# A change to a kernel

A Trainium2 kernel in raw Bass. Each change is traced through the code before it is run; then its result is given, and at the end why.

## The inputs

From the reference program:

~~~python
kernel_name = 'mk_seq_preln_d2_jaxref_r8_53b847'
~~~

The reference program's inputs, by name, type and shape:

~~~text
L0_attn_x: float32 [4, 1024, 128]
L0_attn_W_kv: float32 [128, 32]
L0_attn_g_kv: float32 [32]
L0_attn_W_kdec: float32 [32, 128]
L0_attn_W_vdec: float32 [32, 128]
L0_attn_W_q: float32 [128, 64]
L0_attn_W_qdec: float32 [64, 128]
L0_attn_W_krope: float32 [128, 512]
L0_attn_W_qrope: float32 [64, 512]
L0_attn_W_o: float32 [128, 128]
L0_ffn_router_w: float32 [128, 8]
L0_ffn_router_b: float32 [8]
L0_ffn_w1: float32 [8, 128, 1024]
L0_ffn_w2: float32 [8, 512, 128]
L1_attn_Wqkv: float32 [384, 128]
L1_attn_bqkv: float32 [384]
L1_attn_Wout: float32 [128, 128]
L1_attn_bout: float32 [128]
L1_attn_Wgate: float32 [128, 128]
L1_attn_bgate: float32 [128]
L1_attn_pos_bias: float32 [38, 16]
L1_ffn_ln_gamma: float32 [128]
L1_ffn_ln_beta: float32 [128]
L1_ffn_abel_w: float32 [128, 128]
L1_ffn_abel_b: float32 [128]
L1_ffn_moe_gate_w: float32 [128, 8]
L1_ffn_moe_gate_b: float32 [8]
L1_ffn_ew1: float32 [8, 128, 256]
L1_ffn_eb1: float32 [8, 256]
L1_ffn_ew2: float32 [8, 256, 128]
L1_ffn_eb2: float32 [8, 128]
L1_ffn_gens: float32 [3, 128, 128]
L1_ffn_gc_w: float32 [256, 1]
L1_ffn_gc_b: float32 [1]
~~~

## The kernel

This version passes the check below. Parts that the changes do not touch are left out, as marked.

~~~python
import numpy as np
import concourse.bass as bass
from concourse import mybir
from collections import namedtuple
from contextlib import ExitStack
F32 = mybir.dt.float32
F32R = mybir.dt.float32r
BF16 = mybir.dt.bfloat16
U32 = mybir.dt.uint32
ALU = mybir.AluOpType
ACT = mybir.ActivationFunctionType
AX = mybir.AxisListType
B, T, D = 4, 1024, 128
NT = B * T // 128
# ... lines 15 to 17 left out
SCALE1 = float(8 ** -0.5)
FAR = (48, 64, 96, 128, 192)
WAY = 192
NE = NT + 7
class Lane:
    def __init__(self, eng, own):
        self.eng, self.own, self.n, self.met, self.stage = eng, own, 0, {}, 0
    def wait_ge(self, sem, n):
        n += sem.base
        if n > self.met.get(sem.h.name, 0):
            self.met[sem.h.name] = n
            self.eng.wait_ge(sem.h, n)
    def then(self, ins):
        self.n += 1
        ins.then_inc(self.own.h, 1)
        self.wait_ge(self.own, self.n)
Signal = namedtuple("Signal", "h base")
Work = namedtuple("Work", "kind n at slot before")
class Order:
    def __init__(self, slots):
        self.slots, self.log, self.count, self.items = slots, {r: [] for r in slots}, {}, []
    def add(self, kind, *at, ring=None):
        n = self.count[kind] = self.count.get(kind, 0) + 1
        slot = before = None
        if ring:
            log, size = self.log[ring], self.slots[ring]
            slot, before = len(log) % size, log[-size] if len(log) >= size else None
            log.append((kind, n))
        w = Work(kind, n, at, slot, before)
        self.items.append(w)
        return w
def run_beside(main, side, late, ratio):
    k = -float(late)
    alive = True
    for _ in main:
        k += 1.0
        while alive and k >= ratio:
            k -= ratio
            try:
                next(side)
# ... lines 58 to 61 left out
def all_of(*parts):
    for part in parts:
        for _ in part:
            pass
class Program:
    def __init__(self, nc, ctx, a, out):
        self.nc, self.ctx, self.a, self.out = nc, ctx, a, out
        self.sems = {}
# ... lines 70 to 76 stand in the diff
        self.mv = self.sb(ctx, "mv", [128, 8, 2])
        self.rs = self.sb(ctx, "rs", [128, 8])
        self.half = self.sb(ctx, "half", [128, 8])
        self.barriers = 0
    def sem(self, name):
        if name not in self.sems:
            self.sems[name] = Signal(self.ctx.enter_context(self.nc.semaphore(name)), 0)
        return self.sems[name]
    def again(self, name, old, value):
        self.sems[name] = Signal(self.sem(old).h, self.sem(old).base + value)
    def follow(self, kind, old):
        self.again("pe_" + kind, "pe_" + old, self.order.count[old])
        self.again("rd_" + kind, "rd_" + old, self.order.count[old])
    def made(self, kind):
        return self.sem("pe_" + kind)
    def done(self, kind):
        return self.sem("rd_" + kind)
    def sb(self, st, name, shape, dt=F32):
        return st.enter_context(self.nc.sbuf_tensor(name, shape, dt))
def ln_stats(p, dve, ve, src, n):
    for i in range(n):
        ins = ve.bn_stats(p.stats[:, i, :], src[:, i, :])
# ... lines 99 to 101 left out
        ins = ve.bn_aggr(p.mv[:, i, :], p.stats[:, i, :])
    ins.then_inc(p.sem("v_mean").h, 1)
def ln_rstd(p, pool, ge, w, eps, n):
    pool.wait_ge(p.sem("v_mean"), w.n)
    pool.then(ge.tensor_scalar(p.rs[:, 0:n], p.mv[:, 0:n, 1], eps, 1.0, ALU.add, ALU.mult))
    ge.tensor_tensor(p.rs[:, 0:n], p.rs[:, 0:n], p.half[:, 0:n], ALU.pow).then_inc(p.sem("g_rstd").h, 1)
def ln_apply(p, ve, dst, src, some):
    for i in some:
        ins = ve.tensor_scalar(dst[:, i, :], src[:, i, :], p.mv[:, i, 0:1], p.rs[:, i:i + 1], ALU.subtract, ALU.mult)
# ... lines 111 to 114 left out
def turn_over(te, p, dst, src, n):
    for i in range(n):
        ins = te.transpose(dst[:, 128 * i:128 * i + 128], src[:, i, :], p.ident[:])
    return ins
# ... lines 119 to 126 left out
    for later, kind in enumerate(("rope", "spin", "high", "low")):
        at = 12 + 4 * n + later
        TURNS.setdefault((at // 12, at % 12), []).append((kind, name, i))
class Attn0:
    names = ("wkd", "wvd", "wo0")
    def __init__(self, p, st):
        def sb(name, shape, dt=F32):
            return p.sb(st, name, shape, dt)
        self.tA, self.tB = sb("tA", [128, 2, 512]), sb("tB", [128, 2, 512])
        self.xn = self.tA[:].rearrange("p h (n d) -> p (h n) d", d=128)
# ... lines 137 to 141 left out
        self.later = sb("later", [128, 512])
        self.xnT = sb("xnT", [128, T])
# ... lines 144 to 148 left out
        self.V = [sb(f"V{i}", [128, 8, 16, 9]) for i in range(2)]
        self.P = [sb(f"P{i}", [128, 2, 512]) for i in range(NP0)]
        self.mx, self.first, self.mT = sb("mx", [128, 2, 8]), sb("first", [128, 2, 4]), sb("mT", [16, 128], F32R)
        self.oT, self.rec, self.osum = sb("oT", [128, 512]), sb("rec", [128, 4, 2]), sb("osum", [128, 4, 2, 9])
        self.at, self.aT = sb("at", [128, 8, 128]), sb("aT", [128, 512])
        self.items = self.order(p.order)
    def order(self, o):
        start = len(o.items)
        pend, tails = [], []
# ... lines 158 to 163 left out
        def flush():
            two = (pend.pop(0), pend.pop(0))
# ... lines 166 to 169 left out
        def tail(u, qh):
            o.add("ao", u, qh)
            yield
            o.add("oT", u, qh, ring="S")
            if u % 8 == 7 and qh == 1:
                for k in range(2):
                    yield
                    o.add("aT", u // 8, k, ring="S")
                    yield
                    o.add("wo", u // 8, k, ring="S")
# ... lines 180 to 224 left out
    return (k.P[4], k.P[5]) if w.n in (2, 4) else (k.tA, k.tB)
def attn0_sync(p, k, sp, ye):
# ... lines 227 to 233 left out
    for u in range(NU):
# ... lines 235 to 237 left out
        for name, tiles, high in (("cq", k.Q, 0), ("ck", k.K, 1)):
# ... lines 239 to 244 left out
            for h in range(2):
                r, q = 16 * (2 * u % 8 + h), 8 * (2 * u % 16 + h)
                rope, content = k.RH[name][r:r + 16].bitcast(F32), k.CH[name][q:q + 8].bitcast(F32)
                for at, many, src in ((64, 2, rope[:, high]), (96, 1, content[:, high:high + 1]), (104, 2, content),
                                      (0, 4, rope.rearrange("p a b t -> p (a b) t"))):
                    rows = dst[at:at + many * src.shape[0], h, :].bitcast(F32)
                    ye.dma_start(rows, src).then_inc(p.sem(f"d_q{u % 4}").h, 16)
CONSTS0, WEIGHTS0 = 16 * 4, 16 * 8
def attn0_tensor(p, k, pe, te):
    S, A, W = p.S, p.A, k.W
    for w in k.items:
# ... lines 256 to 273 left out
        elif w.kind in ("cq", "ck"):
# ... lines 275 to 280 left out
            weight, src = (k.wqd, k.xnT) if w.kind == "cq" else (W["wkd"], k.kvT)
# ... lines 282 to 322 left out
        elif w.kind == "pv":
            u, qh, two = w.at
# ... lines 325 to 345 left out
        elif w.kind == "aT":
            b, half = w.at
# ... lines 348 to 356 left out
    S, a = p.S, p.a
    se.dma_start(p.ident[:], a["ident"]).then_inc(p.sem("d_id").h, 16)
# ... lines 359 to 391 left out
        elif w.kind in ("cq", "ck"):
# ... lines 393 to 422 left out
def attn0_vector(p, k, dve, ve):
    S, x = p.S, p.x
    ve.memset(k.later[:, 0:384], 0.0)
    for A in p.A:
# ... lines 427 to 430 left out
    for w in k.items:
# ... lines 432 to 460 left out
        elif w.kind in ("cq", "ck"):
# ... lines 462 to 468 left out
        elif w.kind == "rope":
# ... lines 470 to 480 left out
            src = S[s][:].rearrange("p (h k) -> p h k", h=2)
# ... lines 482 to 500 left out
                ve.tensor_reduce(k.first[:, :, qt - 4], S[s][:].rearrange("p (h k) -> p h k", h=2), AX.X, ALU.max).then_inc(p.done("mx").h, 1)
# ... lines 502 to 534 left out
        elif w.kind == "wo":
            b, half = w.at
            xb = x[:, 8 * b + 4 * half:8 * b + 4 * half + 4, :].rearrange("p n d -> p (n d)")
            dve.wait_ge(p.made("wo"), w.n)
            ve.tensor_tensor(xb, xb, S[s][:, 0:512], ALU.add).then_inc(p.done("wo").h, 1)
def attn0_gpsimd(p, k, pool, ge):
    pool.then(ge.memset(p.half[:], -0.5))
    ge.memset(k.kvT[:], 0.0).then_inc(p.sem("g_kvT0").h, 1)
    for V in k.V:
# ... lines 544 to 548 left out
    for w in k.items:
# ... lines 550 to 566 left out
        elif w.kind == "st" and diagonal(w):
            u, qh, kb, c = w.at
            P, start = k.P[(w.n - 1) % NP0], 0 if kb < 2 else c
# ... lines 570 to 586 left out
        def sb(name, shape, dt=F32):
            return p.sb(st, name, shape, dt)
        self.wt = {n: sb(n, [128, 128]) for n in ("uq", "uk", "uv", "uw", "ug", "uo", "bo")}
        self.bias, self.ms, self.bq = sb("bias1", [128, 4]), sb("ms", [128, 5]), sb("bq", [128, 5])
        self.near, self.far = sb("near", [128, 2, 1024]), sb("far", [128, 3, 80])
        self.blk = sb("blk", [128, 16])
        self.share, self.posi, self.yg = sb("share", [128, 32]), sb("posi", [128, 32], U32), sb("yg", [128, 8, 128])
class Ffn0:
    def __init__(self, p, st):
        def sb(name, shape, dt=F32):
            return p.sb(st, name, shape, dt)
# ... lines 598 to 605 left out
        self.xn = sb("xn0", [128, 32, RW0])
        self.xT = [sb(f"xT0{i}", [128, 1024]) for i in range(2)]
        self.lg, self.m8, self.ex = (sb(n, [128, 8, 8]) for n in ("lg", "m8", "ex"))
# ... lines 609 to 611 left out
        self.tot, self.sc = sb("tot", [128, 256]), [sb(f"scn{i}", [128, 256]) for i in range(2)]
# ... lines 613 to 623 left out
    def order(self, o):
# ... lines 625 to 691 left out
def ffn0_tensor(p, k, pe, te):
    S, A = p.S, p.A
# ... lines 694 to 766 left out
def ffn0_scalar(p, k, act, se):
    S, A = p.S, p.A
    for w in k.items:
        s = w.slot
        if w.kind == "xT0":
# ... lines 772 to 775 left out
            se.activation(k.xT[c % 2][:], S[s][:], ACT.Copy).then_inc(p.done("xT0").h, 1)
# ... lines 777 to 781 left out
        elif w.kind == "turn":
            act.wait_ge(p.made("turn"), w.n)
            if w.n > NH:
                act.wait_ge(p.made("up"), w.n - NH)
            se.activation(k.xgT[(w.n - 1) % NH][:], A[s][:, 0:128], ACT.Copy).then_inc(p.done("turn").h, 1)
        elif w.kind == "up":
            act.wait_ge(p.made("up"), w.n)
            if w.n > 2:
                act.wait_ge(p.done("up"), w.n - 2)
            se.activation(k.th[(w.n - 1) % 2][:], S[s][:, 0:512], ACT.Tanh, scale=0.5).then_inc(p.sem("a_tanh").h, 1)
        elif w.kind == "across":
            act.wait_ge(p.made("across"), w.n)
            if w.n > 2:
                act.wait_ge(p.made("down"), w.n - 2)
            se.activation(k.hT[(w.n - 1) % 2][:], S[s][:, 0:512], ACT.Copy).then_inc(p.done("across").h, 1)
# ... lines 797 to 828 left out
def ffn0_vector(p, k, one, dve, ve):
    S, A, x = p.S, p.A, p.x
    for w in k.items:
        s = w.slot
        if w.kind == "ln1":
            c = w.at[0]
            dve.wait_ge(p.done("wo"), 2 * (c + 1))
# ... lines 836 to 843 left out
        elif w.kind == "ln4":
            c = w.at[0]
            ln_apply(p, ve, k.xn[:, 8 * c:8 * c + 8, 0:128], x[:, 8 * c:8 * c + 8, :], range(4, 8)).then_inc(p.sem("v_xn").h, 1)
        elif w.kind == "lg":
            dve.wait_ge(p.made("lg"), w.n)
            ve.tensor_tensor(k.lg[:], S[s][:, 0:64].rearrange("p (n e) -> p n e", e=8),
                             k.small["rb"][:, None, :].broadcast_to([128, 8, 8]), ALU.add).then_inc(p.done("lg").h, 1)
            dve.wait_ge(p.done("lg"), w.n)
# ... lines 852 to 873 left out
        elif w.kind == "gT":
            dve.wait_ge(p.made("gT"), 1)
            ve.tensor_copy(flat(k.GT), S[s][:, 0:384]).then_inc(p.done("gT").h, 1)
# ... lines 877 to 888 left out
        elif w.kind == "sq":
            n = w.at[0]
            f, ft, f2, ft2 = k.F[n % 2], k.FT[n % 2], k.F[1 - n % 2], k.FT[1 - n % 2]
            dve.wait_ge(p.made("sq"), w.n)
            if w.n == 1:
                dve.wait_ge(p.done("fT"), 1)
            else:
                dve.wait_ge(p.done("sq"), w.n - 1)
            ve.scalar_tensor_tensor(flat(f2), flat(f), 2.0, S[s][:, 0:384], ALU.mult, ALU.add)
            ve.scalar_tensor_tensor(flat(ft2), flat(ft), 2.0, S[s][:, 512:896], ALU.mult, ALU.add).then_inc(p.done("sq").h, 1)
        elif w.kind == "R":
            f, ft = k.F[SQ % 2], k.FT[SQ % 2]
            dve.wait_ge(p.done("sq"), SQ)
# ... lines 902 to 909 left out
        elif w.kind == "up":
# ... lines 911 to 913 left out
            if w.n > NH:
                dve.wait_ge(p.made("across"), w.n - NH)
            ve.tensor_tensor(k.hh[t % NH][:], k.uu[q][:], S[s][:, 512:1024], ALU.mult).then_inc(p.done("up").h, 1)
        elif w.kind == "down":
            t = w.at[0]
            dve.wait_ge(p.made("down"), w.n)
            if t >= 4:
                dve.wait_ge(p.sem(f"d_ys{t % 4}"), 16 * (t // 4))
            ve.tensor_copy(k.yo[t % 4][:], A[s][:, 0:128]).then_inc(p.done("down").h, 1)
    ve.tensor_scalar(one.share[:], one.share[:], 0.5, None, ALU.mult).then_inc(p.sem("v_share").h, 1)
def ffn0_gpsimd(p, k, one, pool, ge):
    ge.memset(k.xn[:, :, 128:RW0], 0.0).then_inc(p.sem("g_ids").h, 1)
    pool.wait_ge(p.sem("d_r0"), 16 * 10)
    pool.wait_ge(p.sem("g_ids"), 1)
    ge.tensor_copy(k.xn[:, :, 128], k.small["idn"][:]).then_inc(p.sem("g_ids").h, 1)
# ... lines 929 to 934 left out
    for n in range(NT):
        ge.indirect_dma_start(k.xs, bass.IndirectOffsetOnAxis(one.posi[:, n:n + 1], 0), k.xn[:, n, :], None).then_inc(p.sem("d_sc0").h, 16)
    pool.wait_ge(p.sem("d_a1"), LOADS1)
    pool.then(ge.tensor_scalar(one.bias[:, 0:1], one.bias[:, 0:1], 0.5, 1.0, ALU.mult, ALU.mult))
    for t in range(NE):
# ... lines 940 to 944 left out
        pool.wait_ge(p.done("down"), t + 1)
        ge.indirect_dma_start(k.ys, bass.IndirectOffsetOnAxis(k.id[t % 4][:, 0:1], 0), k.yo[t % 4][:], None,
                              bounds_check=B * T - 1, oob_is_err=False).then_inc(p.sem(f"d_ys{t % 4}").h, 16)
    for i in range(4):
# ... lines 949 to 954 stand in the diff
            return p.sb(st, name, shape, dt)
        def two(name, shape):
            return [sb(f"{name}{i}", shape) for i in range(2)]
        self.xn, self.xT = sb("xn1", [128, 4, 128]), sb("xT1", [128, WAY + T])
        self.kT, self.Qm, self.q = two("kT", [128, WAY + 512]), two("Qm", [128, 4, 512]), two("qf", [128, 512])
        self.gT, self.vt = [sb(f"gT{i}", [128, 512]) for i in range(3)], sb("vt", [128, 10, 128])
# ... lines 961 to 1021 stand in the diff
    ys = f0.ys.rearrange("(c p r) d -> c p (r d)", c=NCH, p=128)
    def load(c):
# ... lines 1024 to 1027 left out
    for c in range(NCH):
        if c + 2 < NCH:
            sp.wait_ge(p.sem("v_add"), 4 * c + 4)
            load(c + 2)
        sp.wait_ge(p.done("vt"), c + 1)
        if c > 1:
            sp.wait_ge(p.sem("g_lt"), 4 * (c - 1))
        for n, o in enumerate(FAR):
            a, w = o % 128, 2 + 4 * (c % 2) - o // 128
            ye.dma_start(k.Vo[c % 2][a:128, n, :, :], k.vt[0:128 - a, w:w + 4, :]).then_inc(p.sem(f"d_vo{c % 2}").h, 16)
# ... lines 1038 to 1086 stand in the diff
                if turn == 0:
                    pe.wait_ge(p.sem("pe_sc0"), 2 * w.n)
            ins.then_inc(p.made("sc").h, 1)
        elif w.kind == "lo":
# ... lines 1091 to 1182 stand in the diff
    for w in k.items:
        s = w.slot
        if w.kind == "add":
# ... lines 1186 to 1188 left out
            ve.scalar_tensor_tensor(x[:, n, :], one.yg[:, n % 8, :], one.share[:, n:n + 1], x[:, n, :], ALU.mult, ALU.add).then_inc(p.sem("v_add").h, 1)
        elif w.kind == "ln1":
# ... lines 1191 to 1193 left out
        elif w.kind == "ln2":
            ln_mean(p, dve, ve, 4)
        elif w.kind == "ln3":
            c = w.at[0]
            dve.wait_ge(p.sem("v_mean"), w.n)
            dve.wait_ge(p.sem("g_rstd"), w.n)
# ... lines 1200 to 1233 stand in the diff
            ve.tensor_tensor(sc[:], sc[:], mx[:, :, None].broadcast_to([128, 16, 69]), ALU.subtract).then_inc(p.sem("v_sub").h, 1)
# ... lines 1235 to 1249 stand in the diff
            ve.tensor_tensor(k.at[c % 2][:, i, :].rearrange("p (h d) -> p h d", d=8), num,
                             k.rec[:, :, None].broadcast_to([128, 16, 8]), ALU.mult).then_inc(p.done("av").h, 1)
        elif w.kind == "aT1":
            c = w.at[0]
            dve.wait_ge(p.made("aT1"), w.n)
# ... lines 1255 to 1279 stand in the diff
            ge.tensor_tensor(xc, xc, one.wt["bo"][:, None, :].broadcast_to([128, 4, 128]), ALU.add).then_inc(p.sem("g_bo").h, 1)
        elif w.kind == "pd":
# ... lines 1282 to 1288 stand in the diff
            for n, o in enumerate(FAR):
# ... lines 1290 to 1296 stand in the diff
            pool.wait_ge(p.sem(f"d_vo{c % 2}"), VO_LOADS * (c // 2 + 1))
# ... lines 1298 to 1310 stand in the diff
G, NC1 = 4, 8
class Ffn1:
    loads = ("cols", "mw", "mb", "iota", "aw", "ones1", "abr", "tri", "one", "base", "first", "idt", "gca", "gcb", "thr", "upto", "tix1", "t128", "pads")
    def __init__(self, p, st):
        def sb(name, shape, dt=F32):
            return p.sb(st, name, shape, dt)
        def two(name, shape, dt=F32):
            return [sb(f"{name}{i}", shape, dt) for i in range(2)]
# ... lines 1319 to 1330 left out
        self.lg, self.m8 = sb("lg1", [128, G, 8]), sb("m81", [128, G, 8])
# ... lines 1332 to 1342 left out
        self.xT = [sb(f"xqT{i}", [128, 128]) for i in range(4)]
# ... lines 1344 to 1352 left out
    def order(self, o):
        start = len(o.items)
        self.slot = {}
        def step(c):
            new, mid, old = c + 2 < NC1, 0 <= c + 1 < NC1, c >= 0
# ... lines 1358 to 1435 left out
def ffn1_tensor(p, k, pe, te):
    S, A = p.S, p.A
    for w in k.items:
        s = w.slot
        free_slot(p, pe, w)
        if w.kind == "nT":
            c = w.at[0]
            pe.wait_ge(p.sem("v_n2"), c + 1)
            turn_over(te, p, S[s], k.n2[c % 4][0][:, :, 0:128], G).then_inc(p.made("nT").h, 1)
# ... lines 1445 to 1475 left out
        elif w.kind == "turn1":
            t = w.at[0]
            pe.wait_ge(p.sem(f"d_xh{t % NX1}"), 16 * (t // NX1 + 1))
            te.transpose(S[s][:, 0:128], k.xg[t % NX1][:, 0:128], p.ident[:]).then_inc(p.made("turn1").h, 1)
# ... lines 1480 to 1496 left out
    S = p.S
# ... lines 1498 to 1574 left out
def ffn1_vector(p, k, dve, ve):
    S, A, x = p.S, p.A, p.x
    sm = k.small
    expert = {}
    for pair in k.n2:
# ... lines 1580 to 1583 left out
    for w in k.items:
        s = w.slot
        if w.kind == "ln1":
            c, which = w.at
            if which == 0:
                dve.wait_ge(p.done("wo1"), c + 1)
# ... lines 1590 to 1613 left out
        elif w.kind == "top":
            c = w.at[0]
            dve.wait_ge(p.made("lg1"), c + 1)
            ve.tensor_tensor(k.lg[:], A[k.slot["lg1", c]][:, 0:8 * G].rearrange("p (n e) -> p n e", e=8),
                             sm["mb"][:, None, :].broadcast_to([128, G, 8]), ALU.add).then_inc(p.done("lg1").h, 1)
# ... lines 1619 to 1661 left out
        elif w.kind == "down1":
# ... lines 1663 to 1666 left out
            ve.tensor_tensor(k.yo[t % NY1][:, 0:129], A[s][:, 0:129], k.er[:, bass.ds(expert[t] * 129 + 16 * 129, 129)], ALU.add).then_inc(p.done("down1").h, 1)
# ... lines 1668 to 1720 left out
def program(nc, a, out):
# ... lines 1722 to 1727 left out
    one = Ahead1(p, ones)
    with ExitStack() as st:
        f0 = Ffn0(p, st)
    with ExitStack() as st:
        a1 = Attn1(p, st)
# ... lines 1733 to 1739 stand in the diff
    for i in range(4):
        p.again(f"d_xg{i}", f"d_q{i}", 256 * NU // 4)
    for i in range(2):
# ... lines 1743 to 1747 left out
    p.again("d_xq0", "d_sc0", 16 * NT)
    for new, old, n in (("v_id", "a_near", NT), ("v_w", "a_far", NT), ("v_mo", "v_sub", NT), ("v_sum", "v_far", NT), ("v_out", "g_lt", NT),
                        ("a_y0", "v_gate", NCH), ("a_gate", "g_bo", NCH), ("g_diff", "v_add", NT), ("v_pos", "a_ex", B), ("v_oh", "v_hot", B),
# ... lines 1751 to 1824 left out
def rows(w, n=128):
# ... lines 1826 to 1832 left out
def layout(i):
    d = dict(constants())
    d.update({
# ... lines 1836 to 1844 left out
        "gkv": rows(i["L0_attn_g_kv"].reshape(32, 1)),
    })
    w = i["L1_attn_Wqkv"]
    bq = i["L1_attn_bqkv"].reshape(3, 128)
    bg = i["L1_attn_bgate"]
    back = np.full((16, 256), NEG, np.float32)
    back[:, OFFS] = i["L1_attn_pos_bias"].T
    p = np.arange(128)[:, None]
    o = p % 32 + 32 - np.arange(64)[None, :]
    near = np.where((o >= 0) & (o <= 32), back[:, np.clip(o, 0, 32)], NEG).transpose(1, 0, 2)
# ... lines 1855 to 1861 stand in the diff
        "w1": i["L0_ffn_w1"].transpose(1, 0, 2),
        "w2": i["L0_ffn_w2"].reshape(8, 4, 128, 128).transpose(2, 0, 1, 3),
        "uq": w[0:128].T, "uk": w[128:256].T, "uv": w[256:384].T,
        "uw": w[256:384].T.reshape(128, 8, 2, 8).transpose(0, 2, 1, 3).reshape(128, 128),
        "ug": i["L1_attn_Wgate"].T, "uo": i["L1_attn_Wout"].T,
        "bias1": np.stack([bg, bq[2], bq[0], bq[1]], 1),
        "ms": ms, "blk": (heads[:, None] == np.arange(16)[None, :]).astype(np.float32),
        "near": np.stack([near, edge], 1).reshape(128, 2, 1024).astype(np.float32),
        "far": far.reshape(128, 3, 80).astype(np.float32),
        "bo": spread(i["L1_attn_bout"]),
        "aw": i["L1_ffn_abel_w"],
        "cols": np.stack([np.broadcast_to(i["L1_ffn_gc_b"], (128,)), i["L1_ffn_ln_gamma"], i["L1_ffn_ln_beta"]], 1),
# ... lines 1874 to 1897 left out
~~~

## The check

Each version is built for the chip and then run in the instruction-level simulator with its race detector on. The run must end, and the outputs must be finite and agree with the reference within bounds. A version can fail by a data race, a semaphore race, a deadlock, NaN or inf, wrong values, a read of memory that it has not written, or a refusal by the build. The simulator fills memory that was never written with NaN and refuses most reads of bytes that still belong to an earlier tile. The race detector takes semaphore waits and drains, with what follows from them, as order. Queue order serves between TensorE's matmuls and transposes, except in the row-tile case below; on another engine it does not order a compute instruction's write after an earlier compute instruction's read, whatever the distance. It also counts as data races, when nothing orders them, two engines on one PSUM bank and 32-partition quadrant, reads included; two matmuls from different row tiles of one tiling mode into one bank and quadrant; and two Pool instructions in which different Q7 cores both read or both write the same 16 partitions, the cores being counted from each operand's start partition. A wait on an engine's compute instruction covers its earlier compute instructions. Most reads of SBUF or PSUM bytes last written under another tensor's name are refused, padding included.

## Change 1, to the kernel above

~~~diff
--- before.py
+++ after.py
@@ -70,7 +70,9 @@
         self.full, self.read = {}, {}
         self.S = [ctx.enter_context(nc.psum_tensor(f"S{i}", [128, 1024], F32)) for i in range(3)]
         self.A = [ctx.enter_context(nc.psum_tensor(f"A{i}", [128, 512], F32)) for i in range(2)]
-        self.order = Order({"S": 3, "A": 2})
+        self.order = Order({"S": 3, "A": 2, "C": 1, "P": 1, "L": 1, "V": 1, "X": 2})
+        self.C, self.P, self.L, self.V = self.S[0], self.S[1], self.A[0], self.A[1]
+        self.X = [self.S[2][:, 512 * i:512 * i + 512] for i in range(2)]
         self.x = self.sb(ctx, "x", [128, NT, D])
         self.ident = self.sb(ctx, "ident", [128, 128])
         self.stats = self.sb(ctx, "stats", [128, 8, 6])
@@ -949,6 +951,10 @@
         pool.wait_ge(p.sem(f"d_ys{i}"), 16 * len(range(i, NE, 4)))
 NQ = 4 * B * 2
 NCH = 2 * B
+PLACES = {(0, 0): (("vw", 0, 0),), (0, 1): (("vw", 0, 1),), (0, 2): (("aT1", -2), ("ln3", 1), ("bo", 1)),
+          (1, 0): (("xT1", 1),), (1, 1): (("wo1", -2),), (1, 2): (("k1", 1, 0),),
+          (2, 0): (("k1", 1, 1),), (2, 1): (("qg", 1),), (2, 2): (("qm", 1), ("gg", 1)),
+          (3, 0): (("vt", 1),), (3, 2): (("ln1", 2), ("ln2", 2))}
 class Attn1:
     def __init__(self, p, st):
         def sb(name, shape, dt=F32):
@@ -961,61 +967,51 @@
         self.Vo, self.VB = two("Vo", [128, 5, 4, 128]), two("VB", [128, 16, 8, 18])
         self.prod, self.sc, self.mx = two("prod", [128, 5, 128]), two("sc", [128, 16, 69]), two("mx1", [128, 16])
         self.pr, self.pt = [sb(f"pr{i}", [128, 1024]) for i in range(3)], two("pt", [128, 1024])
-        self.pl = [sb(f"pl{i}", [128, 16, 5]) for i in range(4)]
-        self.lt, self.ls, self.lg = sb("lt", [128, 5, 128]), sb("ls", [128, 2, 128]), two("lgf", [128, 128])
+        self.pl = [sb(f"pl{i}", [128, 16, 5]) for i in range(5)]
+        self.lt, self.ls, self.lg = sb("lt", [128, 5, 128]), sb("ls", [128, 2, 128]), [sb(f"lgf{i}", [128, 128]) for i in range(3)]
         self.den, self.rec, self.num = sb("den", [128, 16]), sb("rec1", [128, 16]), sb("num", [128, 128])
         self.at, self.ga = two("at1", [128, 4, 128]), sb("ga", [128, 512])
         self.items = self.order(p.order)
     def order(self, o):
         start = len(o.items)
-        tails = []
-        def prepare(c):
-            for kind in ("ln1", "ln2"):
-                o.add(kind, c)
-            yield
-            o.add("ln3", c)
-            o.add("xT1", c, ring="S")
-            yield
-            o.add("k1", c, ring="S")
-            o.add("qg", c, ring="S")
-            yield
-            o.add("vt", c, ring="S")
-            o.add("vw", c, ring="S")
-            yield
-        def tail(c):
-            yield
-            o.add("aT1", c, ring="S")
-            yield
-            o.add("wo1", c, ring="S")
+        slotted = ("vw", "aT1", "xT1", "wo1", "k1", "qg", "gg", "vt")
+        def piece(name, *at):
+            o.add(name, *at, ring="X" if name in slotted else None)
+        def place(c, i, spot):
+            for name, later, *half in PLACES.get((i, spot), ()):
+                if 0 <= c + later < NCH:
+                    piece(name, c + later, *half)
         for n in range(8):
             o.add("add", n)
-        all_of(prepare(0))
-        coming = None
+        for name, *at in (("ln1", 0), ("ln2", 0), ("ln3", 0), ("bo", 0), ("xT1", 0), ("ln1", 1), ("ln2", 1), ("k1", 0, 0), ("k1", 0, 1),
+                          ("qg", 0), ("qm", 0), ("gg", 0), ("vt", 0)):
+            piece(name, *at)
         o.add("pd", 0)
-        for t in range(NT + 3):
+        for t in range(NT + 4):
             c, i = t // 4, t % 4
-            if i == 0 and c + 1 < NCH:
-                coming = prepare(c + 1)
-            if t >= 3:
-                o.add("av", t - 3, ring="A")
-                if (t - 3) % 4 == 3:
-                    tails.append(tail((t - 3) // 4))
-            if 0 <= t - 2 < NT:
-                o.add("pt", t - 2, ring="S")
-            if t < NT:
-                o.add("sc", t, ring="S")
-                o.add("lo", t, ring="A")
-            if coming and c + 1 < NCH:
-                next(coming, None)
+            if 0 <= t - 3 < NT:
+                o.add("pt", t - 3, ring="P")
             if t + 1 < NT:
                 o.add("pd", t + 1)
-            if tails and next(tails[0], 0) == 0:
-                tails.pop(0)
-            if t < NT and 4 * (c + 2) + i < NT:
+            if 0 <= t - 1 < NT:
+                o.add("fix", t - 1)
+            place(c, i, 0)
+            if t >= 4:
+                o.add("av", t - 4, ring="V")
+            if t < NT:
+                o.add("sc", t, ring="C")
+            place(c, i, 1)
+            if 0 <= t - 1 < NT:
+                o.add("exp", t - 1)
+            if 0 <= t - 3 < NT:
+                o.add("lt", t - 3)
+            if t < NT:
+                o.add("lo", t, ring="L")
+            if 4 * (c + 2) + i < NT:
                 o.add("add", 4 * (c + 2) + i)
-        while tails:
-            if next(tails[0], 0) == 0:
-                tails.pop(0)
+            place(c, i, 2)
+        piece("aT1", NCH - 1)
+        piece("wo1", NCH - 1)
         return o.items[start:]
 VO_LOADS = 16 * 9
 def attn1_sync(p, k, one, f0, sp, ye):
@@ -1038,49 +1034,49 @@
             if a:
                 ye.dma_start(k.Vo[c % 2][0:a, n, :, :], k.vt[128 - a:128, w - 1:w + 3, :]).then_inc(p.sem(f"d_vo{c % 2}").h, 16)
 def attn1_tensor(p, k, one, pe, te):
-    S, A = p.S, p.A
+    C, P, X, L, V = p.C, p.P, p.X, p.L, p.V
     pe.wait_ge(p.sem("d_a1"), LOADS1)
     for w in k.items:
         s = w.slot
         free_slot(p, pe, w)
         if w.kind == "xT1":
             pe.wait_ge(p.sem("v_xn"), 2 * B + w.n)
-            turn_over(te, p, S[s], k.xn, 4).then_inc(p.made("xT1").h, 1)
+            turn_over(te, p, X[s], k.xn, 4).then_inc(p.made("xT1").h, 1)
         elif w.kind == "k1":
-            at = 512 * (w.at[0] % 2)
-            pe.wait_ge(p.done("xT1"), w.n)
+            at = 512 * (w.at[0] % 2) + 352 * w.at[1]
+            pe.wait_ge(p.done("xT1"), w.at[0] + 1)
             pe.wait_ge(p.sem("v_pads"), 1)
-            for i in range(2):
-                ins = te.matmul(S[s][:, 512 * i:512 * i + 352], one.wt["uk"][:], k.xT[:, at + 352 * i:at + 352 * i + 352], start=True, stop=True)
-            ins.then_inc(p.made("k1").h, 1)
+            te.matmul(X[s][:, 0:352], one.wt["uk"][:], k.xT[:, at:at + 352], start=True, stop=True).then_inc(p.made("k1").h, 1)
         elif w.kind == "qg":
             at = WAY + 512 * (w.at[0] % 2)
-            te.matmul(S[s][:, 0:512], one.wt["uq"][:], k.xT[:, at:at + 512], start=True, stop=True)
-            te.matmul(S[s][:, 512:1024], one.wt["ug"][:], k.xT[:, at:at + 512], start=True, stop=True).then_inc(p.made("qg").h, 1)
+            te.matmul(X[s], one.wt["uq"][:], k.xT[:, at:at + 512], start=True, stop=True).then_inc(p.made("qg").h, 1)
+        elif w.kind == "gg":
+            at = WAY + 512 * (w.at[0] % 2)
+            te.matmul(X[s], one.wt["ug"][:], k.xT[:, at:at + 512], start=True, stop=True).then_inc(p.made("gg").h, 1)
         elif w.kind == "vt":
             at = WAY + 512 * (w.at[0] % 2)
             for i in range(4):
-                ins = te.matmul(S[s][:, 128 * i:128 * i + 128], k.xT[:, at + 128 * i:at + 128 * i + 128], one.wt["uv"][:], start=True, stop=True)
+                ins = te.matmul(X[s][:, 128 * i:128 * i + 128], k.xT[:, at + 128 * i:at + 128 * i + 128], one.wt["uv"][:], start=True, stop=True)
             ins.then_inc(p.made("vt").h, 1)
         elif w.kind == "vw":
             at = WAY - 32 + 512 * (w.at[0] % 2)
-            for i in range(16):
+            for i in range(8 * w.at[1], 8 * w.at[1] + 8):
                 for e in range(2):
-                    ins = te.matmul(S[s][64 * e:64 * e + 64, 64 * i:64 * i + 64], k.xT[:, at + 32 * i:at + 32 * i + 64],
+                    ins = te.matmul(X[s][64 * e:64 * e + 64, 64 * (i % 8):64 * (i % 8) + 64], k.xT[:, at + 32 * i:at + 32 * i + 64],
                                     one.wt["uw"][:, 64 * e:64 * e + 64], start=True, stop=True, tile_position=(0, 64 * e))
             ins.then_inc(p.made("vw").h, 1)
         elif w.kind == "sc":
             t = w.at[0]
             c, i = t // 4, t % 4
-            pe.wait_ge(p.done("k1"), c + 1)
-            pe.wait_ge(p.done("qg"), c + 1)
+            pe.wait_ge(p.done("k1"), 2 * c + 2)
+            pe.wait_ge(p.sem("a_qm"), c + 1)
             for turn in range(2):
                 for j in range(4):
                     for g in (turn, 2 + turn):
                         rows, h = slice(32 * g, 32 * g + 32), 4 * g + j
                         for q in range(4):
                             at = WAY - 32 + 128 * i + 32 * q
-                            ins = te.matmul(S[s][32 * q:32 * q + 32, 64 * h:64 * h + 64], k.Qm[c % 2][rows, j, 128 * i + 32 * q:128 * i + 32 * q + 32],
+                            ins = te.matmul(C[32 * q:32 * q + 32, 64 * h:64 * h + 64], k.Qm[c % 2][rows, j, 128 * i + 32 * q:128 * i + 32 * q + 32],
                                             k.kT[c % 2][rows, at:at + 64], start=True, stop=True, tile_position=(32 * g, 32 * q))
                         if turn == 0 and j == 3:
                             ins.then_inc(p.sem("pe_sc0").h, 1)
@@ -1091,92 +1087,110 @@
             t = w.at[0]
             pe.wait_ge(p.sem("g_prod"), w.n)
             for n in range(5):
-                ins = te.matmul(A[s][:, 16 * n:16 * n + 16], k.prod[t % 2][:, n, :], one.blk[:], start=True, stop=True)
+                ins = te.matmul(L[:, 16 * n:16 * n + 16], k.prod[t % 2][:, n, :], one.blk[:], start=True, stop=True)
             ins.then_inc(p.made("lo").h, 1)
         elif w.kind == "pt":
             t = w.at[0]
             pe.wait_ge(p.sem("a_near"), w.n)
             for i in range(0, 1024, 128):
-                ins = te.transpose(S[s][:, i:i + 128], k.pr[t % 3][:, i:i + 128], p.ident[:])
+                ins = te.transpose(P[:, i:i + 128], k.pr[t % 3][:, i:i + 128], p.ident[:])
             ins.then_inc(p.made("pt").h, 1)
         elif w.kind == "av":
             t = w.at[0]
             c, i = t // 4, t % 4
             pe.wait_ge(p.done("pt"), w.n)
-            pe.wait_ge(p.done("vw"), c + 1)
+            pe.wait_ge(p.done("vw"), 2 * c + 1 + i // 2)
             for pair in range(8):
                 for q in range(4):
-                    ins = te.matmul(A[s][32 * q:32 * q + 32, 18 * pair:18 * pair + 18], k.pt[t % 2][:, 128 * pair + 32 * q:128 * pair + 32 * q + 32],
+                    ins = te.matmul(V[32 * q:32 * q + 32, 18 * pair:18 * pair + 18], k.pt[t % 2][:, 128 * pair + 32 * q:128 * pair + 32 * q + 32],
                                     k.VB[c % 2][:, 4 * i + q, pair, :], start=True, stop=True, tile_position=(0, 32 * q))
             ins.then_inc(p.made("av").h, 1)
         elif w.kind == "aT1":
             c = w.at[0]
             pe.wait_ge(p.done("av"), 4 * c + 4)
-            turn_over(te, p, S[s], k.at[c % 2], 4).then_inc(p.made("aT1").h, 1)
+            turn_over(te, p, X[s], k.at[c % 2], 4).then_inc(p.made("aT1").h, 1)
         elif w.kind == "wo1":
             pe.wait_ge(p.done("aT1"), w.n)
             for j in range(4):
                 c = slice(128 * j, 128 * j + 128)
-                ins = te.matmul(S[s][:, c], k.ga[:, c], one.wt["uo"][:], start=True, stop=True)
+                ins = te.matmul(X[s][:, c], k.ga[:, c], one.wt["uo"][:], start=True, stop=True)
             ins.then_inc(p.made("wo1").h, 1)
 def attn1_scalar(p, k, one, act, se):
-    S = p.S
+    P, X = p.P, p.X
     for w in k.items:
         s = w.slot
         if w.kind == "xT1":
             c = w.at[0]
             act.wait_ge(p.made("xT1"), w.n)
-            if w.n > 1:
-                act.wait_ge(p.made("vw"), w.n - 1)
+            if c:
+                act.wait_ge(p.made("vw"), 2 * c)
             at = WAY + 512 * (c % 2)
-            se.activation(k.xT[:, at:at + 512], S[s][:, 0:512], ACT.Copy).then_inc(p.done("xT1").h, 1)
+            se.activation(k.xT[:, at:at + 512], X[s], ACT.Copy).then_inc(p.done("xT1").h, 1)
         elif w.kind == "k1":
-            c = w.at[0]
+            c, half = w.at
             act.wait_ge(p.made("k1"), w.n)
             act.wait_ge(p.sem("d_a1"), LOADS1)
             if c > 1:
                 act.wait_ge(p.made("sc"), 4 * (c - 1))
                 act.wait_ge(p.sem("g_prod"), 4 * (c - 1))
-            src = S[s][:].rearrange("p (h n) -> p h n", h=2)[:, :, 0:352]
-            se.activation(k.kT[c % 2][:].rearrange("p (h n) -> p h n", h=2), src, ACT.Identity, bias=one.bias[:, 3:4]).then_inc(p.done("k1").h, 1)
+            se.activation(k.kT[c % 2][:, 352 * half:352 * half + 352], X[s][:, 0:352], ACT.Identity, bias=one.bias[:, 3:4]).then_inc(p.done("k1").h, 1)
         elif w.kind == "qg":
             c = w.at[0]
             act.wait_ge(p.made("qg"), w.n)
+            act.wait_ge(p.sem("g_ones1"), 1)
+            if c > 1:
+                act.wait_ge(p.sem("g_prod"), 4 * (c - 1))
+            se.activation(k.q[c % 2][:], X[s], ACT.Identity, bias=one.bq[:, 0:1], scale=one.ms[:, 4:5]).then_inc(p.done("qg").h, 1)
+        elif w.kind == "qm":
+            c = w.at[0]
+            act.wait_ge(p.done("qg"), c + 1)
+            if c > 1:
+                act.wait_ge(p.made("sc"), 4 * (c - 1))
+            for j in range(4):
+                ins = se.activation(k.Qm[c % 2][:, j, :], k.q[c % 2][:], ACT.Identity, scale=one.ms[:, j:j + 1])
+            ins.then_inc(p.sem("a_qm").h, 1)
+        elif w.kind == "gg":
+            c = w.at[0]
+            act.wait_ge(p.made("gg"), w.n)
             act.wait_ge(p.sem("g_ones1"), 1)
             if c > 2:
                 act.wait_ge(p.done("aT1"), c - 2)
-            if c > 1:
-                act.wait_ge(p.made("sc"), 4 * (c - 1))
-                act.wait_ge(p.sem("g_prod"), 4 * (c - 1))
-            for j in range(4):
-                se.activation(k.Qm[c % 2][:, j, :], S[s][:, 0:512], ACT.Identity, bias=one.bq[:, j:j + 1], scale=one.ms[:, j:j + 1])
-            se.activation(k.q[c % 2][:], S[s][:, 0:512], ACT.Identity, bias=one.bq[:, 4:5], scale=one.ms[:, 4:5])
-            se.activation(k.gT[c % 3][:], S[s][:, 512:1024], ACT.Tanh, bias=one.bias[:, 0:1], scale=0.5).then_inc(p.done("qg").h, 1)
+            se.activation(k.gT[c % 3][:], X[s], ACT.Tanh, bias=one.bias[:, 0:1], scale=0.5).then_inc(p.done("gg").h, 1)
         elif w.kind == "vt":
             c = w.at[0]
             at = 2 + 4 * (c % 2)
             act.wait_ge(p.made("vt"), w.n)
             if c:
                 act.wait_ge(p.sem(f"d_vo{(c - 1) % 2}"), VO_LOADS * ((c - 1) // 2 + 1))
-            se.activation(k.vt[:, at:at + 4, :], S[s][:, 0:512].rearrange("p (n d) -> p n d", d=128), ACT.Copy).then_inc(p.done("vt").h, 1)
-        elif w.kind == "sc":
+            se.activation(k.vt[:, at:at + 4, :], X[s].rearrange("p (n d) -> p n d", d=128), ACT.Copy).then_inc(p.done("vt").h, 1)
+        elif w.kind == "vw":
+            c, half = w.at
+            act.wait_ge(p.made("vw"), w.n)
+            act.wait_ge(p.sem("g_ones1"), 1)
+            if c > 1:
+                act.wait_ge(p.made("av"), 4 * (c - 1))
+            for e in range(2):
+                rows = slice(64 * e, 64 * e + 64)
+                ins = se.activation(k.VB[c % 2][rows, 8 * half:8 * half + 8, :, 9 * e:9 * e + 8], X[s][rows, :].rearrange("p (n h d) -> p n h d", n=8, h=8), ACT.Copy)
+            ins.then_inc(p.done("vw").h, 1)
+        elif w.kind == "exp":
             t = w.at[0]
             act.wait_ge(p.sem("v_sub"), w.n)
             if t > 2:
                 act.wait_ge(p.made("pt"), t - 2)
             se.activation(k.pr[t % 3][:].rearrange("p (h n) -> p h n", h=16), k.sc[t % 2][:, :, 0:64], ACT.Exp).then_inc(p.sem("a_near").h, 1)
-            if t > 3:
-                act.wait_ge(p.sem("g_lt"), t - 3)
-                act.wait_ge(p.sem("v_far"), t - 3)
-            se.activation(k.pl[t % 4][:], k.sc[t % 2][:, :, 64:69], ACT.Exp).then_inc(p.sem("a_far").h, 1)
+            if t > 4:
+                act.wait_ge(p.sem("g_lt"), t - 4)
+                act.wait_ge(p.sem("v_far"), t - 4)
+            se.activation(k.pl[t % 5][:], k.sc[t % 2][:, :, 64:69], ACT.Exp).then_inc(p.sem("a_far").h, 1)
         elif w.kind == "pt":
             t = w.at[0]
             act.wait_ge(p.made("pt"), w.n)
             if t > 1:
                 act.wait_ge(p.made("av"), t - 1)
-            se.activation(k.pt[t % 2][:], S[s][:], ACT.Copy).then_inc(p.done("pt").h, 1)
+            se.activation(k.pt[t % 2][:], P[:], ACT.Copy).then_inc(p.done("pt").h, 1)
 def attn1_vector(p, k, one, dve, ve):
-    S, A, x = p.S, p.A, p.x
+    C, X, L, V, x = p.C, p.X, p.L, p.V, p.x
     ve.memset(k.xT[:, 0:WAY], 0.0)
     ve.memset(k.vt[:, 0:2, :], 0.0).then_inc(p.sem("v_pads").h, 1)
     dve.wait_ge(p.sem("d_a1"), LOADS1)
@@ -1200,34 +1214,21 @@
             if c:
                 dve.wait_ge(p.made("xT1"), c)
             ln_apply(p, ve, k.xn, x[:, 4 * c:4 * c + 4, :], range(4)).then_inc(p.sem("v_xn").h, 1)
-        elif w.kind == "qg":
-            c = w.at[0]
-            dve.wait_ge(p.done("qg"), w.n)
+        elif w.kind == "gg":
+            c = w.at[0]
+            dve.wait_ge(p.done("gg"), w.n)
             ve.tensor_scalar(k.gT[c % 3][:], k.gT[c % 3][:], 1.0, 0.5, ALU.add, ALU.mult).then_inc(p.sem("v_gate").h, 1)
-        elif w.kind == "vw":
-            c = w.at[0]
-            dve.wait_ge(p.made("vw"), w.n)
-            dve.wait_ge(p.sem("g_ones1"), 1)
-            if c > 1:
-                dve.wait_ge(p.made("av"), 4 * (c - 1))
-            for e in range(2):
-                rows = slice(64 * e, 64 * e + 64)
-                ins = ve.tensor_copy(k.VB[c % 2][rows, :, :, 9 * e:9 * e + 8], S[s][rows, :].rearrange("p (n h d) -> p n h d", n=16, h=8))
-            ins.then_inc(p.done("vw").h, 1)
-        elif w.kind == "sc":
-            t = w.at[0]
-            sc = k.sc[t % 2]
+        elif w.kind == "fix":
+            t = w.at[0]
+            sc, mx = k.sc[t % 2], k.mx[t % 2]
             dve.wait_ge(p.made("sc"), w.n)
             if t > 1:
                 dve.wait_ge(p.sem("a_far"), t - 1)
             table = one.near[:, 1 if t % 8 == 0 else 0, :].rearrange("p (h n) -> p h n", h=16)
-            ve.tensor_tensor(sc[:, :, 0:64], S[s][:].rearrange("p (h n) -> p h n", h=16), table, ALU.add).then_inc(p.done("sc").h, 1)
-        elif w.kind == "lo":
-            t = w.at[0]
-            sc, mx = k.sc[t % 2], k.mx[t % 2]
+            ve.tensor_tensor(sc[:, :, 0:64], C[:].rearrange("p (h n) -> p h n", h=16), table, ALU.add).then_inc(p.done("sc").h, 1)
             dve.wait_ge(p.made("lo"), w.n)
             table = one.far[:, min(t % 8, 2), :].rearrange("p (h n) -> p h n", h=16)
-            ve.tensor_tensor(sc[:, :, 64:69], A[s][:, 0:80].rearrange("p (n h) -> p h n", h=16), table, ALU.add).then_inc(p.done("lo").h, 1)
+            ve.tensor_tensor(sc[:, :, 64:69], L[:, 0:80].rearrange("p (n h) -> p h n", h=16), table, ALU.add).then_inc(p.done("lo").h, 1)
             dve.wait_ge(p.done("sc"), w.n)
             dve.wait_ge(p.done("lo"), w.n)
             dve.then(ve.tensor_reduce(mx[:], sc[:], AX.X, ALU.max))
@@ -1235,15 +1236,15 @@
         elif w.kind == "av":
             t = w.at[0]
             c, i = t // 4, t % 4
-            o = A[s][:, 0:144].rearrange("p (h d) -> p h d", d=9)
+            o = V[:, 0:144].rearrange("p (h d) -> p h d", d=9)
             dve.wait_ge(p.sem("a_far"), w.n)
-            dve.then(ve.tensor_reduce(k.den[:], k.pl[t % 4][:], AX.X, ALU.add))
+            dve.then(ve.tensor_reduce(k.den[:], k.pl[t % 5][:], AX.X, ALU.add))
             dve.wait_ge(p.made("av"), w.n)
             dve.then(ve.tensor_tensor(k.den[:], k.den[:], o[:, :, 8], ALU.add))
             ve.reciprocal(k.rec[:], k.den[:]).then_inc(p.sem("v_far").h, 1)
             dve.wait_ge(p.sem("g_lt"), w.n)
             num = k.num[:].rearrange("p (h d) -> p h d", d=8)
-            dve.then(ve.tensor_tensor(num, k.lg[t % 2][:].rearrange("p (h d) -> p h d", d=8), o[:, :, 0:8], ALU.add))
+            dve.then(ve.tensor_tensor(num, k.lg[t % 3][:].rearrange("p (h d) -> p h d", d=8), o[:, :, 0:8], ALU.add))
             dve.wait_ge(p.sem("v_far"), w.n)
             if c > 1:
                 dve.wait_ge(p.made("aT1"), c - 1)
@@ -1255,25 +1256,25 @@
             dve.wait_ge(p.sem("v_gate"), c + 1)
             if w.n > 1:
                 dve.wait_ge(p.made("wo1"), w.n - 1)
-            ve.scalar_tensor_tensor(k.ga[:], S[s][:, 0:512], one.bias[:, 1:2], k.gT[c % 3][:], ALU.add, ALU.mult).then_inc(p.done("aT1").h, 1)
+            ve.scalar_tensor_tensor(k.ga[:], X[s], one.bias[:, 1:2], k.gT[c % 3][:], ALU.add, ALU.mult).then_inc(p.done("aT1").h, 1)
         elif w.kind == "wo1":
             c = w.at[0]
             xc = x[:, 4 * c:4 * c + 4, :].rearrange("p n d -> p (n d)")
             dve.wait_ge(p.made("wo1"), w.n)
             dve.wait_ge(p.sem("g_bo"), c + 1)
-            ve.tensor_tensor(xc, xc, S[s][:, 0:512], ALU.add).then_inc(p.done("wo1").h, 1)
+            ve.tensor_tensor(xc, xc, X[s], ALU.add).then_inc(p.done("wo1").h, 1)
 def attn1_gpsimd(p, k, one, pool, ge):
     for v in k.VB:
         pool.then(ge.memset(v[:], 0.0))
         pool.then(ge.memset(v[0:64, :, :, 8:9], 1.0))
         pool.then(ge.memset(v[64:128, :, :, 17:18], 1.0))
     pool.wait_ge(p.sem("d_a1"), LOADS1)
-    pool.then(ge.tensor_tensor(one.bq[:], one.ms[:], one.bias[:, 2:3].broadcast_to([128, 5]), ALU.mult))
+    pool.then(ge.tensor_tensor(one.bq[:, 0:1], one.ms[:, 4:5], one.bias[:, 2:3], ALU.mult))
     ge.memset(k.num[:], 0.0).then_inc(p.sem("g_ones1").h, 1)
     for w in k.items:
         if w.kind == "ln2":
             ln_rstd(p, pool, ge, w, 1e-5, 4)
-        elif w.kind == "xT1":
+        elif w.kind == "bo":
             c = w.at[0]
             xc = p.x[:, 4 * c:4 * c + 4, :]
             pool.wait_ge(p.sem("v_xn"), 2 * B + w.n)
@@ -1282,7 +1283,7 @@
             t = w.at[0]
             c, i = t // 4, t % 4
             q, kT, prod = k.q[c % 2][:, 128 * i:128 * i + 128], k.kT[c % 2], k.prod[t % 2]
-            pool.wait_ge(p.done("k1"), c + 1)
+            pool.wait_ge(p.done("k1"), 2 * c + 2)
             pool.wait_ge(p.done("qg"), c + 1)
             if t > 1:
                 pool.wait_ge(p.made("lo"), t - 1)
@@ -1290,7 +1291,7 @@
                 at = WAY + 128 * i - o
                 ins = ge.tensor_tensor(prod[:, n, :], q, kT[:, at:at + 128], ALU.mult)
             ins.then_inc(p.sem("g_prod").h, 1)
-        elif w.kind == "pt":
+        elif w.kind == "lt":
             t = w.at[0]
             c, i = t // 4, t % 4
             pool.wait_ge(p.sem("a_far"), w.n)
@@ -1298,13 +1299,13 @@
             v = k.Vo[c % 2][:, :, i, :].rearrange("p n (h d) -> p n h d", d=8)
             if t:
                 pool.wait_ge(p.sem("g_lt"), t)
-            share = k.pl[t % 4][:].rearrange("p h n -> p n h")[:, :, :, None].broadcast_to([128, 5, 16, 8])
+            share = k.pl[t % 5][:].rearrange("p h n -> p n h")[:, :, :, None].broadcast_to([128, 5, 16, 8])
             pool.then(ge.tensor_tensor(k.lt[:].rearrange("p n (h d) -> p n h d", d=8), v, share, ALU.mult))
             pool.then(ge.tensor_tensor(k.ls[:], k.lt[:, 0:2, :], k.lt[:, 2:4, :], ALU.add))
             pool.then(ge.tensor_tensor(k.ls[:, 0, :], k.ls[:, 0, :], k.ls[:, 1, :], ALU.add))
-            if t > 1:
-                pool.wait_ge(p.done("av"), t - 1)
-            ge.tensor_tensor(k.lg[t % 2][:], k.ls[:, 0, :], k.lt[:, 4, :], ALU.add).then_inc(p.sem("g_lt").h, 1)
+            if t > 2:
+                pool.wait_ge(p.done("av"), t - 2)
+            ge.tensor_tensor(k.lg[t % 3][:], k.ls[:, 0, :], k.lt[:, 4, :], ALU.add).then_inc(p.sem("g_lt").h, 1)
 CAP, RW, YW = B * T + 128, 144, 132
 NE1 = 2 * NT + 7
 NX1, NY1 = 6, 5
@@ -1733,7 +1734,7 @@
     ones.close()
     with ExitStack() as st:
         f1 = Ffn1(p, st)
-    for kind, old in (("xT1", "xnT"), ("aT1", "aT"), ("k1", "turn"), ("qg", "up"), ("vt", "across"), ("vw", "down"), ("sc", "sq"),
+    for kind, old in (("xT1", "xnT"), ("aT1", "aT"), ("k1", "turn"), ("gg", "wo"), ("qg", "up"), ("vt", "across"), ("vw", "down"), ("sc", "sq"),
                       ("lo", "count"), ("pt", "gT"), ("av", "ex"), ("wo1", "lg"), ("nT", "fuse"), ("lg1", "kvT"), ("ab", "cq"), ("rank", "ck"),
                       ("fold", "st"), ("turn1", "mx"), ("up1", "v"), ("down1", "mxT")):
         p.follow(kind, old)
@@ -1855,7 +1856,7 @@
     edge = np.where((p < 32)[:, :, None] & (np.arange(64) < 32)[None, None, :], NEG, near)
     far = np.stack([np.where((p + 128 * t >= np.array(FAR))[:, None, :], back[:, list(FAR)][None], NEG) for t in range(3)], 1)
     heads = np.arange(128) // 8
-    ms = np.stack([np.where(heads % 4 == j, SCALE1, 0.0) for j in range(4)] + [np.full(128, SCALE1)], 1).astype(np.float32)
+    ms = np.stack([np.where(heads % 4 == j, 1.0, 0.0) for j in range(4)] + [np.full(128, SCALE1)], 1).astype(np.float32)
     d.update({
         "rw": i["L0_ffn_router_w"],
         "rb": spread(i["L0_ffn_router_b"]),
~~~

### Trace

1. Hunks in order.
- `Order` gains rings C, P, L, V (one slot each) and X (two). C=S0, P=S1, L=A0, V=A1, and X is the two 512-column banks of S2.
- `PLACES` sets when chunk pieces run.
- `pl` goes from 4 to 5 buffers and `lg` from 2 to 3. `order` is rewritten: av lags sc by 4, pt and lt by 3, fix and exp by 1.
- Tensor: k1 and vw become halves, qg splits into qg and gg, and sc waits `a_qm`.
- Scalar: k1 halves, `qm` reads `k.q`, gg is separate, vw moves here from Vector, and sc becomes exp.
- Vector: `fix` merges sc and lo.
- Pool: `bq` is one column, "bo" and "lt" are kinds, and `lg` is modulo 3.
- `follow` maps gg to wo. `ms` masks become 1.0.

2. Do the new rings drop a wait on entry? Their logs start empty, so the first sc has `before` None although S0 served ffn0. The first PE write is xT1(0), which waits `v_xn` at 2B+1. That needs ln3(0), hence the adds, hence `yg`, loaded from `ys` after the down results were scattered. The lines for the load's wait are left out. `v_xn` is also a later DVE instruction than every ffn0 DVE read, and down follows the Scalar copies of across. Later PE items sit behind that wait, so entry is ordered.

3. Exit into ffn1: the S ring's `before` now names ffn0 items. PE's last wait in attn1 is `done("aT1")` 8, which leaves only the DVE read of wo1(7). X has 10 pieces per chunk, 80 in all, so that one is index 79, X[1]. The printed nT waits `v_n2`, a DVE signal issued after `attn1_vector`, and ln1 there waits `done("wo1")`; it covers the read. Whether some unseen ffn1 item precedes nT on PE cannot be read from the printed lines.

4. Schedule by hand.
- Prelude: adds 0-7, ln1/ln2/ln3(0), bo(0), xT1(0), ln1/ln2(1), k1, qg, qm, gg, vt, pd(0).
- t=0: pd 1, vw(0,0), sc 0, vw(0,1), lo 0, add 8, ln3(1), bo(1).
- t=4: pt 1, pd 5, fix 3, vw(1,0), av 0, sc 4, vw(1,1), exp 3, lt 1, lo 4, add 12, ln3(2), bo(2).
- t=32: aT1(6). t=33: wo1(6). t=35: av 31. Then aT1(7) and wo1(7).
Every chunk's pieces appear once.

5. Is each one-slot ring free in time? sc t waits `done("sc")` of t-1, made by fix t-1 in the same trip but earlier. lo t waits that same fix. pt t-3 waits the Scalar copy of pt t-4. av t-4 waits `done("av")`, whose last DVE op follows both PSUM reads of V. Each holds with no cycle, and X's two slots are separate banks, so PE in one and a reader in the other do not collide.

6. Rotating buffers.
- `pl[t%5]`: exp t waits `g_lt` and `v_far` at t-4, covering item t-5; for t=5 both need 1, from lt 0 (trip 3) and av 0 (trip 4), and exp 5 is in trip 6.
- `lg[t%3]`: lt t waits `done("av")` t-2, covering av t-3.
- `pr[t%3]`: exp waits `made("pt")` t-2, covering t-3.
- `pt[t%2]`: waits av t-1, covering av t-2.
- `sc[t%2]`: fix t waits `a_far` t-1, covering exp t-2.
All counts match, and each awaited item is earlier in the order.

7. `k.q` is now read by Scalar itself. Could qg(c) overwrite it while qm(c-2) still reads? Scalar queue order is no order for that. But k1(c), earlier on Scalar, waits `made("sc")` 4(c-1). The sc of chunk c-2 waited `a_qm` c-1, so qm(c-2) has completed. The read after write is closed by `act.wait_ge(p.done("qg"), c + 1)`. Qm's own overwrite waits `made("sc")` 4(c-1).

8. `xT`: xT1(c) on Scalar waits `made("vw")` 2c. vw gives two counts per chunk, so chunks 0..c-1 are finished, including the 32-column reach back into the other half; k1, qg, gg and vt precede vw on PE. For c=1 the count is 2, met at t=0 before xT1(1) at t=1. Odd k1 reads 512..1215, the previous tail included. k1 halves read 352 columns each, 704 = 192+512 in total.

9. VB: vw half h fills blocks 8h..8h+7, and tile i reads 4i..4i+3, so `2*c + 1 + i // 2` is the right count. Overwrite waits `made("av")` 4(c-1), that is, av 0..4c-5; the last was in trip 4c-1 and vw(c) is in trip 4c. The Pool memsets precede `g_ones1`, waited on Scalar.

10. LayerNorm in the prelude: ln1/ln2(1) follow ln3(0) on DVE. Does bn_aggr overwrite `mv` while ln3(0) still reads? bn_aggr reads the new stats, so it needs a wait on bn_stats, which would cover the earlier apply; those lines (99 to 101) are left out. Pool's `rs` write follows `v_mean`, later than ln3(0) on DVE. `xn` rewriting waits `made("xT1")` c.

11. Could the DMA loop deadlock? vt(c) in trip 4c-1 waits `d_vo` of c-1, which needs vt(c-1) and lt up to 4(c-2), all earlier. lt 4c in trip 4c+3 needs Vo(c), which waits `g_lt` 4(c-1), trip 4c-2. add 4(c+2) needs load(c+2) after `v_add` 4c+4, met two chunks earlier. No cycle appears.

12. Values: q = S·Wx + S·b with `bq[:, 0:1]` = ms4·bias2, and Qm masks it by 1.0, equal to the former scaled masks. gT keeps its 0.5 scale and bias. `gT[c%3]` overwrite waits aT1 c-2, covering chunk c-3.

13. Semaphores: rd_wo passes from DVE to Scalar and rd_down likewise, but Scalar's first increments follow the `v_xn` chain, after the old waits. `a_qm` is new. SBUF grows by 320+512 bytes per partition.

14. No fault is found. The riskiest new access is qg's rewrite of `k.q`, closed by k1's `made("sc")` wait; the residue is the unseen first PE items of ffn1. The forecast is a pass.

Verdict before the run: it passes the check (chance of passing: 80 in 100).

### Result

The version passed the check. It also gave the right result on a Trainium2 chip.

## Why change 1 passed

A near version failed with a data race:

~~~text
PsumBankConflict: PSUM bank conflict (core 0): PE WRITE(A0) and the earlier DVE READ(A0) both use PSUM bank 6, partitions 0-31, and nothing orders them: the earlier instruction is DVE instruction #2303 and engine PE is only synchronized with DVE instructions through #2301.
Prior Instruction I-10189 : DVE TensorTensor wait:S[pe_count]>=2 out=[dt.float32@sc0_set+64:[[1104, 128], [69, 16], [1, 5]]] in=[dt.float32@A0_set:[[512, 128], [1, 16], [16, 5]], dt.float32@far_set:[[240, 128], [1, 80]]] op=AluOpType.add  update:S[rd_count]++1
[cut]
~~~

From that version to this one (the hunks that bear on the fault; 14 others are left out):

~~~diff
--- before.py
+++ after.py
@@ -71,8 +71,7 @@
         self.S = [ctx.enter_context(nc.psum_tensor(f"S{i}", [128, 1024], F32)) for i in range(3)]
         self.A = [ctx.enter_context(nc.psum_tensor(f"A{i}", [128, 512], F32)) for i in range(2)]
-        self.order = Order({"S": 3, "A": 2, "C": 2, "P": 1, "L": 2, "V": 2, "X": 1})
-        self.C, self.P, self.X = self.S[0:2], self.S[2], self.A[1]
-        self.L = [self.A[0][:, 80 * i:80 * i + 80] for i in range(2)]
-        self.V = [self.A[0][:, 160 + 144 * i:304 + 144 * i] for i in range(2)]
+        self.order = Order({"S": 3, "A": 2, "C": 1, "P": 1, "L": 1, "V": 1, "X": 2})
+        self.C, self.P, self.L, self.V = self.S[0], self.S[1], self.A[0], self.A[1]
+        self.X = [self.S[2][:, 512 * i:512 * i + 512] for i in range(2)]
         self.x = self.sb(ctx, "x", [128, NT, D])
         self.ident = self.sb(ctx, "ident", [128, 128])
@@ -1043,20 +1042,20 @@
         if w.kind == "xT1":
             pe.wait_ge(p.sem("v_xn"), 2 * B + w.n)
-            turn_over(te, p, X, k.xn, 4).then_inc(p.made("xT1").h, 1)
+            turn_over(te, p, X[s], k.xn, 4).then_inc(p.made("xT1").h, 1)
         elif w.kind == "k1":
             at = 512 * (w.at[0] % 2) + 352 * w.at[1]
             pe.wait_ge(p.done("xT1"), w.at[0] + 1)
             pe.wait_ge(p.sem("v_pads"), 1)
-            te.matmul(X[:, 0:352], one.wt["uk"][:], k.xT[:, at:at + 352], start=True, stop=True).then_inc(p.made("k1").h, 1)
+            te.matmul(X[s][:, 0:352], one.wt["uk"][:], k.xT[:, at:at + 352], start=True, stop=True).then_inc(p.made("k1").h, 1)
         elif w.kind == "qg":
             at = WAY + 512 * (w.at[0] % 2)
-            te.matmul(X[:], one.wt["uq"][:], k.xT[:, at:at + 512], start=True, stop=True).then_inc(p.made("qg").h, 1)
+            te.matmul(X[s], one.wt["uq"][:], k.xT[:, at:at + 512], start=True, stop=True).then_inc(p.made("qg").h, 1)
         elif w.kind == "gg":
             at = WAY + 512 * (w.at[0] % 2)
-            te.matmul(X[:], one.wt["ug"][:], k.xT[:, at:at + 512], start=True, stop=True).then_inc(p.made("gg").h, 1)
+            te.matmul(X[s], one.wt["ug"][:], k.xT[:, at:at + 512], start=True, stop=True).then_inc(p.made("gg").h, 1)
         elif w.kind == "vt":
             at = WAY + 512 * (w.at[0] % 2)
             for i in range(4):
-                ins = te.matmul(X[:, 128 * i:128 * i + 128], k.xT[:, at + 128 * i:at + 128 * i + 128], one.wt["uv"][:], start=True, stop=True)
+                ins = te.matmul(X[s][:, 128 * i:128 * i + 128], k.xT[:, at + 128 * i:at + 128 * i + 128], one.wt["uv"][:], start=True, stop=True)
             ins.then_inc(p.made("vt").h, 1)
         elif w.kind == "vw":
@@ -1064,5 +1063,5 @@
             for i in range(8 * w.at[1], 8 * w.at[1] + 8):
                 for e in range(2):
-                    ins = te.matmul(X[64 * e:64 * e + 64, 64 * (i % 8):64 * (i % 8) + 64], k.xT[:, at + 32 * i:at + 32 * i + 64],
+                    ins = te.matmul(X[s][64 * e:64 * e + 64, 64 * (i % 8):64 * (i % 8) + 64], k.xT[:, at + 32 * i:at + 32 * i + 64],
                                     one.wt["uw"][:, 64 * e:64 * e + 64], start=True, stop=True, tile_position=(0, 64 * e))
             ins.then_inc(p.made("vw").h, 1)
@@ -1089,5 +1088,5 @@
             pe.wait_ge(p.sem("g_prod"), w.n)
             for n in range(5):
-                ins = te.matmul(L[s][:, 16 * n:16 * n + 16], k.prod[t % 2][:, n, :], one.blk[:], start=True, stop=True)
+                ins = te.matmul(L[:, 16 * n:16 * n + 16], k.prod[t % 2][:, n, :], one.blk[:], start=True, stop=True)
             ins.then_inc(p.made("lo").h, 1)
         elif w.kind == "pt":
@@ -1110,14 +1109,15 @@
             c = w.at[0]
             pe.wait_ge(p.done("av"), 4 * c + 4)
-            turn_over(te, p, X, k.at[c % 2], 4).then_inc(p.made("aT1").h, 1)
+            turn_over(te, p, X[s], k.at[c % 2], 4).then_inc(p.made("aT1").h, 1)
         elif w.kind == "wo1":
             pe.wait_ge(p.done("aT1"), w.n)
             for j in range(4):
                 c = slice(128 * j, 128 * j + 128)
-                ins = te.matmul(X[:, c], k.ga[:, c], one.wt["uo"][:], start=True, stop=True)
+                ins = te.matmul(X[s][:, c], k.ga[:, c], one.wt["uo"][:], start=True, stop=True)
             ins.then_inc(p.made("wo1").h, 1)
 def attn1_scalar(p, k, one, act, se):
     P, X = p.P, p.X
     for w in k.items:
+        s = w.slot
         if w.kind == "xT1":
             c = w.at[0]
~~~

The riskiest place is PSUM sharing. This version gives each ring its own bank or banks: C is S0, P is S1, and `self.L, self.V = self.A[0], self.A[1]`, while X takes the two 512-column halves of S2. With `Order({... "C": 1, "P": 1, "L": 1, "V": 1, "X": 2})` a PE item reuses a slot only after `free_slot`; its body is not printed, but `before` names the previous item of that slot, whose `done` signal marks its reader finished. Ring order is then bank order, because no two slots of these five rings share a bank.

The near version packed L and V, two slots each, into `self.A[0]` as column ranges. Its rings protected columns. The message shows PE writing A0 while the DVE add that reads A0 with the [step, count] pairs [1, 16], [16, 5] and adds `far_set` (the `lo` half of `fix`) is unordered: PE was synchronized with DVE only through #2301, and the read is #2303. The PE writer is not named; likely the other `lo` slot or an `av`. The rule, from the check and the PSUM page, is bank and 32-partition quadrant, not address.

Here lo t waits for `done("lo")` of t-1, and av writes A1.

The trace in hindsight. The forecast was right. Step 5 decided it: one-slot rings on separate banks, with each reader's signal awaited before the next PE write. Steps 6 to 9 recount correctly: `pl` modulo 5, `lg` modulo 3, vw at `2*c + 1 + i // 2`, k1 halves of 352.

Steps 2, 3 and 10 rested on left-out lines (the load's wait, early ffn1 items, lines 99 to 101); the pass settles these doubts for the simulator, and the chip run gave right values.

To carry over. When PSUM rings are re-cut, check that no two slots that can be live together share a bank and quadrant, since disjoint columns of one bank still conflict; then check that each slot's reader is awaited before its next write.
